# A change to a kernel

A Trainium2 kernel in Tile. Each change is traced through the code before it is run; then its result is given, and at the end why.

## The inputs

From the reference program:

~~~python
kernel_name = 'mk_conv_seq_d2_conv_nchw128_9ff37a'
~~~

The reference program's inputs, by name, type and shape:

~~~text
x: float32 [16, 128, 56, 56]
L0_conv_pos_w: float32 [128, 1, 3, 3]
L0_conv_pos_b: float32 [128]
L0_conv_ln1_g: float32 [128]
L0_conv_ln1_b: float32 [128]
L0_conv_qkv_w: float32 [128, 384]
L0_conv_qkv_b: float32 [384]
L0_conv_lepe_w: float32 [128, 1, 5, 5]
L0_conv_lepe_b: float32 [128]
L0_conv_wo_w: float32 [128, 128]
L0_conv_wo_b: float32 [128]
L0_conv_ln2_g: float32 [128]
L0_conv_ln2_b: float32 [128]
L0_conv_mlp_w1: float32 [128, 384]
L0_conv_mlp_b1: float32 [384]
L0_conv_mlp_w2: float32 [384, 128]
L0_conv_mlp_b2: float32 [128]
L1_conv_conv_w: float32 [128, 128, 3, 3]
L1_conv_conv_b: float32 [128]
L1_conv_gn_w: float32 [128]
L1_conv_gn_b: float32 [128]
L1_conv_in_proj_w: float32 [64, 16]
L1_conv_conv1d_w: float32 [32, 1, 4]
L1_conv_conv1d_b: float32 [32]
L1_conv_x_proj_w: float32 [33, 32]
L1_conv_dt_proj_w: float32 [32, 1]
L1_conv_dt_proj_b: float32 [32]
L1_conv_A_log: float32 [32, 16]
L1_conv_D: float32 [32]
L1_conv_out_proj_w: float32 [16, 32]
~~~

## The kernel

This version passes the check below. Parts that the changes do not touch are left out, as marked.

~~~python
from contextlib import ExitStack
import numpy as np
import concourse.bass as bass
import concourse.tile as tile
from concourse import mybir
from concourse._compat import with_exitstack
F32 = mybir.dt.float32
F32R = mybir.dt.float32r
U32 = mybir.dt.uint32
AF = mybir.ActivationFunctionType
ALU = mybir.AluOpType
AX = mybir.AxisListType
PSUM = bass.MemoryType.PSUM
P = 128
H = W = 56
HW = H * W
WIN = 7
NW = WIN * WIN
WP = 64
BLK = 448
NBLK = HW // BLK
UNITS = 13
HEADS = 4
HD = 32
TOPK = 4
SCALE = P ** -0.5
LN_EPS = 1e-6
GN_EPS = 1e-5
EXP_LN = "natural_log_exp_and_others"
ST = 5
STACK = 3
PS0 = 3
PS1 = 1
LEAD = 0.6
L0_WEIGHT = 200.0
SLOTS = ((0, 0), (0, 1), (0, 3), (1, 3))
ROUNDS = ((0, 0), (0, 1), (1, -1), (1, 1), (2, 0), (3, -1), (3, 1), (4, 0))
VW = W + 4
VR = 64
VN = 8 * VW + 4
VS = 1
_PERM = np.concatenate([np.arange(0, P, 2), np.arange(1, P, 2)])
def _vectors(cols):
    return np.ascontiguousarray(np.stack(cols, axis=1))
def _depthwise(w, taps):
    own = np.arange(32)
    out = np.zeros((len(taps[0]), 32, len(taps), 4, 32), np.float32)
    for r, slots in enumerate(taps):
        for s, tap in enumerate(slots):
            if tap is not None:
                for cb in range(4):
                    out[s, own, r, cb, own] = w[32 * cb : 32 * cb + 32, tap[0], tap[1]]
    return out.reshape(-1, len(taps), 4, 32)
def _taps3():
    return [[(s, r) for s in range(3)] for r in range(3)]
def _taps5():
    seen, taps = set(), []
    for oy, ox in ROUNDS:
        taps.append([])
        for sy, sx in SLOTS:
            tap = (oy + sy, ox + sx)
            new = tap not in seen and all(0 <= v < 5 for v in tap)
            seen |= {tap} if new else set()
            taps[-1].append(tap if new else None)
    assert len(seen) == 25
    return taps
def _layer0_arrays(w):
    c = np.ascontiguousarray
# ... lines 69 to 71 left out
    vec += [*w["qkv_b"].reshape(3, P), *w["mlp_b1"].reshape(3, P)]
    return {
        "a_pos": _depthwise(w["pos_w"][_PERM][:, 0], _taps3()),
        "a_lepe": _depthwise(w["lepe_w"][:, 0], _taps5()),
# ... lines 76 to 81 left out
def _layer0_constants():
    mean = np.full((P, P), 1.0 / P, np.float32)
    centre = np.zeros((P, 3, 3), np.float32)
    centre[:, 1, 1] = 1.0
    head = np.arange(P) // HD % 2
    return {
        "k_ident": np.eye(P, dtype=np.float32),
        "k_mean": mean,
        "k_centre": np.eye(P, dtype=np.float32) - mean,
        "k_res": _depthwise(centre, _taps3()),
        "k_head": np.stack([head == 0, head == 1], axis=1).astype(np.float32),
    }
def _layer1_arrays(w):
# ... lines 95 to 97 left out
    kern = w["conv1d_w"][:, 0, :]
    wx = np.zeros((8, 16, 8, 32), np.float32)
    kx = np.zeros((8, 16, 8, 32), np.float32)
    wz = np.zeros((8, 16, 8, 32), np.float32)
    for l in range(8):
        wz[l, :, l, :] = inp[32:].T
        for k in range(4):
            src = l - 3 + k
            if src >= 0:
                wx[src, :, l, :] = inp[:32].T
                kx[src, :, l, :] = kern[:, k][None, :]
    xp = w["x_proj_w"]
    wp = np.zeros((4, 32, 2, 4, 32), np.float32)
    wo = np.zeros((4, 32, 4, 16), np.float32)
    for l in range(4):
        wp[l, :, 0, l, :] = xp[0][:, None]
        wp[l, :, 1, l, :] = xp[1:].T
        wo[l, :, l, :] = w["out_proj_w"].T
    vec = [w["conv_b"][_PERM], w["gn_w"][_PERM], w["gn_b"][_PERM]]
    vec += [np.tile(w[k], 4) for k in ("conv1d_b", "dt_proj_b", "D")]
    row = np.concatenate([np.tile(w["dt_proj_w"][:, 0], 4), w["A_log"].reshape(-1)])
# ... lines 119 to 129 left out
def _layer1_constants():
    group = _PERM // 32
    gmask = (group[:, None] == group[None, :]).astype(np.float32) / 32.0
    own = np.zeros((4, 32, 32, 16), np.float32)
    for d in range(32):
        own[:, d, d] = 1.0
    return {"k_ident": np.eye(P, dtype=np.float32), "k_gmask": gmask, "k_own": own.reshape(P, 512)}
def _load(nc, pool, ap, name):
    t = pool.tile(list(ap.shape), F32, tag=name, name=name)
    nc.sync.dma_start(t, ap)
    return t
class ActOrder:
    def __init__(self, tc):
        self.tc = tc
        self.set, self.first, self.run = None, None, []
    def __call__(self, name, ins):
        if name != self.set:
            first = ins
            if name == "exp":
                first = self.tc.nc.scalar.preload_act_table_set(EXP_LN)
                self._after(ins, first)
            for other in self.run:
                self._after(first, other)
            self.set, self.first, self.run = name, first, []
        else:
            self._after(ins, self.first)
        self.run.append(ins)
    def _after(self, ins, other):
        self.tc.add_manual_dep(
            ins.ins, other.ins.name,
            mybir.DependencyInfo(mybir.DependencyClass.NoSync, mybir.DependencyReason.DATA),
            reason="table sets",
        )
class Layer0:
    def __init__(self, ctx, tc, act, x, t, x1):
        self.tc, self.nc, self.act, self.x1 = tc, tc.nc, act, x1
# ... lines 166 to 168 left out
        cst = ctx.enter_context(tc.tile_pool(name="l0c", bufs=1))
        self.w = ctx.enter_context(tc.tile_pool(name="l0w", bufs=1))
        self.ps = ctx.enter_context(tc.tile_pool(name="l0p", bufs=PS0, space=PSUM))
        self.dram = ctx.enter_context(tc.tile_pool(name="l0d", bufs=2, space=bass.MemoryType.DRAM))
        fix = ctx.enter_context(tc.tile_pool(name="l0f", bufs=1, space=bass.MemoryType.DRAM))
# ... lines 174 to 180 left out
        self.ident = _load(nc, cst, t["k_ident"], "ident0")
# ... lines 182 to 187 left out
        self.bias = bias = cst.tile([P, 6], F32, tag="bias", name="bias")
# ... lines 189 to 195 left out
        self.qsb = cst.tile([P, 2, 2], F32, tag="qsb", name="qsb")
        nc.vector.tensor_scalar_mul(self.qsb[:, 0, :], head, SCALE)
        nc.vector.tensor_scalar_mul(self.qsb[:, 1, :], self.qsb[:, 0, :], bias[:, 0:1])
        self.qk64 = cst.tile([P, 2], F32, tag="qk64", name="qk64")
        nc.vector.tensor_scalar_mul(self.qk64, bias[:, 0:2], float(WP))
        self.eps = cst.tile([P, 1], F32, tag="eps0", name="eps0")
        nc.vector.memset(self.eps, LN_EPS)
        self.vd = [fix.tile([P, VR, VW], F32, tag=f"vd{k}", name=f"vd{k}") for k in range(2)]
        with tc.tile_pool(name="l0i", bufs=1) as w1:
            res = _load(nc, w1, t["k_res"], "res_k")
            nc.vector.tensor_add(self.pos, self.pos, res)
            zero = w1.tile([P, 8, VW], F32, tag="zero", name="zero")
# ... lines 208 to 211 left out
        self.q = cst.tile([P, WIN, 2, 2, WP], F32, tag="q", name="q")
        nc.gpsimd.memset(self.q, 0.0)
        self.mlps = []
        self.done = set()
    def tile_ps(self, shape, name):
        return self.ps.tile(shape, F32, tag="a", name=name)
    def blk(self, tag, name, bufs=2):
        return self.w.tile([P, BLK], F32, tag=tag, name=name, bufs=bufs)
    def load(self, b, i):
        xs = self.w.tile([96, 4, 8, W], F32, tag="xs", name=f"xs_{b}_{i}", bufs=1)
# ... lines 222 to 269 left out
    def project(self, b, i, y, ysum, qd, kvd, vd):
# ... lines 271 to 275 left out
        q = self.w.tile([P, WIN, 2, WP], F32, tag="qkv", name=f"q_{n}", bufs=2)
        kv = self.w.tile([P, WIN, 2, WP], F32, tag="qkv", name=f"kv_{n}", bufs=2)
# ... lines 278 to 301 left out
    def route(self, b, ysum):
        nc = self.nc
        qk = self.w.tile([P, 2, NW], F32, tag="qk", name=f"qk_{b}")
# ... lines 305 to 310 left out
        logits = self.w.tile([NW, NW], F32, tag="logits", name=f"logits_{b}")
        nc.vector.tensor_copy(logits, pl)
        top = self.w.tile([NW, 8], F32, tag="top", name=f"top_{b}")
        ix = self.w.tile([NW, 8], U32, tag="ix", name=f"ix_{b}", bufs=2)
# ... lines 315 to 318 left out
    def queries(self, i, qd, k):
        for p in range(2):
            rows = slice(64 * p, 64 * p + 64)
            self.nc.sync.dma_start(self.q[rows, k, p], qd[rows, WIN * i + k.start : WIN * i + k.stop])
    def row_load(self, b, i, xhd, vd):
        nc = self.nc
        n = f"{b}_{i}"
        xh = self.blk("xh", f"xhr_{n}")
        nc.sync.dma_start(xh, xhd[:, i * BLK : (i + 1) * BLK])
        return xh, [self.shifted(b, i, 0, vd)]
    def shifted(self, b, i, half, vd):
        vs = self.w.tile([P, 4, VN], F32, tag="vs", name=f"vs_{b}_{i}_{half}", bufs=VS)
        flat = vd.rearrange("(cb j) r w -> j cb (r w)", cb=4)
        for s, (sy, sx) in enumerate(SLOTS):
            at = (8 * i + 4 * half + sy + 1) * VW + sx - 1
            self.nc.sync.dma_start(vs[32 * s : 32 * s + 32], flat[:, :, at : at + VN])
        return vs
# ... lines 336 to 349 left out
    def gather(self, n, w, kvd, ix):
        nc = self.nc
        sel = self.w.tile([P, 2, TOPK, WP], F32, tag="sel", name=f"sel_{n}", bufs=3)
        _, vs = nc.values_load_multi_w_load_instructions(
            ix[w : w + 1, 0:TOPK], engines=(mybir.EngineType.SP,), min_val=0, max_val=NW - 1,
            skip_runtime_bounds_check_because="the indices are at most 48",
        )
        for j in range(TOPK):
            nc.sync.dma_start(
                sel[:, :, j, :], kvd[:, bass.ds(vs[j], 1)].rearrange("c o s p -> c (o s) p")
            )
        return sel
    def scores(self, n, q, sel):
# ... lines 363 to 372 left out
        v = self.w.tile([P, 2, P], F32, tag="v", name=f"v_{n}", bufs=2)
        nc.scalar.copy(v, pv)
        st = self.w.tile([P, 3, 2], F32, tag="sst", name=f"sst_{n}", bufs=2)
        nc.vector.tensor_reduce(st[:, 0, :], ps, AX.X, ALU.max, negate=True)
        e = self.w.tile([P, 2, 256], F32, tag="e", name=f"e_{n}", bufs=2)
# ... lines 378 to 383 left out
    def attend(self, n, ps, e, v, lepe, out):
# ... lines 385 to 389 left out
        at = self.w.tile([P, 2, 2, P], F32, tag="att", name=f"att_{n}", bufs=2)
# ... lines 391 to 401 left out
    def row_end(self, b, i, o, xh):
        nc = self.nc
        n = f"{b}_{i}"
        pw = self.tile_ps([P, BLK], f"pw_{n}")
        nc.tensor.matmul(pw, lhsT=self.wo, rhs=o, start=True, stop=True)
        x2 = self.blk("x2", f"x2_{n}", 2)
        nc.vector.scalar_tensor_tensor(x2, pw, self.wo_b, xh, ALU.add, ALU.add)
        return x2
    def mlp(self, b, i, x2, y2):
# ... lines 411 to 413 left out
        hid = self.w.tile([P, 3, BLK], F32, tag="hid", name=f"hid_{n}")
# ... lines 415 to 424 left out
        self.done.add((b, i))
    def flush(self, count=9):
        now, self.mlps = self.mlps[:count], self.mlps[count:]
        for m in now:
            self.mlp(*m)
    def image(self, b):
        w = self.w
        qd = self.dram.tile([P, NW, 2, WP], F32, tag="qd", name=f"qd_{b}")
        kvd = self.dram.tile([P, NW, 2, WP], F32, tag="kvd", name=f"kvd_{b}")
        xhd = self.dram.tile([P, HW], F32, tag="xhd", name=f"xhd_{b}")
        vd = self.vd[b % 2]
        ysum = w.tile([P, NW], F32, tag="ysum", name=f"ysum_{b}", bufs=2)
        xh = {0: self.position(b, 0, self.load(b, 0), xhd)}
        yield 2
        y = {}
        for i in range(NBLK):
            if i + 1 < NBLK:
                xh[i + 1] = self.position(b, i + 1, self.load(b, i + 1), xhd)
                yield 2.5
            y = self.blk("y", f"y1_{b}_{i}", 1)
            self.normed(f"1_{b}_{i}", xh.pop(i), y, True)
            yield 1.5
            yield from self.project(b, i, y, ysum, qd, kvd, vd)
        ix = self.route(b, ysum)
        yield 1
        rows = {0: self.row_load(b, 0, xhd, vd)}
        self.queries(0, qd, slice(0, WIN))
        sels = {}
        for k in range(2):
            sels[k] = self.gather(f"{b}_{k}", k, kvd, ix)
        yield 1
        held = None
        tail = []
        for k in range(NW):
            i, c = divmod(k, WIN)
            n = f"{b}_{k}"
            if c == 0:
                xr, vs = rows.pop(i)
                le = self.blk("lepe", f"lepe_{b}_{i}", 1)
                o = self.blk("o", f"o_{b}_{i}")
                self.lepe(b, i, 0, vs[0], le)
                yield 3.3
                self.lepe(b, i, 1, self.shifted(b, i, 1, vd), le)
                yield 3.3
            if c == 3 and i + 1 < NBLK:
                rows[i + 1] = self.row_load(b, i + 1, xhd, vd)
            if k + 2 < NW:
                sels[k + 2] = self.gather(f"{b}_{k + 2}", k + 2, kvd, ix)
            sel = sels.pop(k)
            now = self.scores(n, self.q[:, c], sel)
            if c in (3, WIN - 1) and i + 1 < NBLK:
                self.queries(i + 1, qd, slice(0, 4) if c == 3 else slice(4, WIN))
            yield 1
            if held:
                self.attend(*held)
            if tail:
                tail.pop(0)()
            yield 1
            cut = slice(8 * c, 8 * c + 8)
            held = (
                n, *now, le.rearrange("c (r x) -> c r x", r=8)[:, :, cut],
# ... lines 486 to 490 left out
        for step in tail:
            yield 1
            step()
    def tail(self, b, i, o, xh):
        s = {}
        def first():
            s["x2"] = self.row_end(b, i, o, xh)
        def second():
            s["y2"] = self.blk("y2", f"y2_{b}_{i}", 2)
            self.normed(f"2_{b}_{i}", s["x2"], s["y2"], False)
        def third():
            self.mlps.append((b, i, s["x2"], s["y2"]))
        return [first, second, third]
    def run(self):
        for b in range(self.NB):
            yield from self.image(b)
class Unit:
    def __init__(self, b, u):
        self.b, self.u, self.n = b, u, f"{b}_{u}"
        self.T, self.S = (2, P) if u < UNITS - 1 else (1, 64)
        self.N = self.T * self.S
        self.at = 256 * u
class Layer1:
    def __init__(self, ctx, tc, act, x1, t, out, ident, need, between):
        self.tc, self.nc, self.act, self.x1 = tc, tc.nc, act, x1
        self.need, self.between, self.k = need, between, 0
        nc = tc.nc
        self.NB = out.shape[0]
        self.outv = out.rearrange("b (c two) h w -> b two c (h w)", two=2)
        cst = ctx.enter_context(tc.tile_pool(name="l1c", bufs=1))
        self.dram = ctx.enter_context(tc.tile_pool(name="l1d", bufs=2, space=bass.MemoryType.DRAM))
        self.ps_x = ctx.enter_context(tc.tile_pool(name="l1px", bufs=2, space=PSUM))
        self.ps = ctx.enter_context(tc.tile_pool(name="l1pg", bufs=PS1, space=PSUM))
        self.conv = _load(nc, cst, t["b_conv"], "conv")
        self.wx = wx = _load(nc, cst, t["b_wx"], "wx")
        self.wz = _load(nc, cst, t["b_wz"], "wz")
        wp = _load(nc, cst, t["b_wp"], "wp")
        self.wo = _load(nc, cst, t["b_wo"], "wo1")
        vec = _load(nc, cst, t["b_vec"], "vec1")
        self.ident = ident
        self.gmask = _load(nc, cst, t["k_gmask"], "gmask")
        self.conv_b, self.gn_w, self.gn_b, self.c1_b, self.dt_b, self.d_w = (
            vec[:, i : i + 1] for i in range(6)
        )
        self.amat = amat = cst.tile([P, 512], F32R, tag="amat", name="amat")
        self.wp = wp.rearrange("p (k x) -> p k x", k=2)
        with tc.tile_pool(name="l1i", bufs=1) as w1:
            kx = _load(nc, w1, t["b_kx"], "kx")
            row = _load(nc, w1, t["b_row"], "row1")
            own = _load(nc, w1, t["k_own"], "own")
            nc.vector.tensor_mul(wx, wx, kx)
            nc.vector.tensor_mul(wp[:, 0:P], wp[:, 0:P], row[:, 0:P])
            full = row[:, P:]
            act(full, full, AF.Exp, "exp")
            nc.vector.scalar_tensor_tensor(full, full, -1.0, own, ALU.mult, ALU.mult)
            high = w1.tile([P, 512], F32R, tag="ahigh", name="ahigh")
            nc.vector.tensor_copy(high, full)
            for piece in range(4):
                rows = slice(32 * piece, 32 * piece + 32)
                if piece % 2 == 0:
                    nc.vector.tensor_copy(amat[rows], full[rows])
                else:
                    nc.vector.tensor_sub(amat[rows], full[rows], high[rows].bitcast(F32))
        self.w = ctx.enter_context(tc.tile_pool(name="l1w", bufs=1))
    def tile_ps(self, shape, name):
        return self.ps.tile(shape, F32, tag="g", name=name)
    def convolve(self, b, i, yd):
        nc = self.nc
        n = f"{b}_{i}"
        self.need(b, min(i + 1, NBLK - 1))
        top, end = max(8 * i - 1, 0), min(8 * i + 9, H)
        xb = self.w.tile([P, 10, W], F32, tag="xb", name=f"xb_{n}", bufs=2)
        nc.sync.dma_start(
            xb[:, 0 : end - top], self.x1[b][:, top * W : end * W].rearrange("c (h w) -> c h w", w=W)
        )
        pc = self.tile_ps([P, 8, W], f"pc_{n}")
        taps = [4] + [k for k in range(9) if k != 4]
        for k in taps:
            dy, dx = divmod(k, 3)
            r0, r1 = max(0, 1 - dy - 8 * i), min(8, H + 1 - dy - 8 * i)
            c0, c1 = max(0, 1 - dx), min(W, W + 1 - dx)
            y0 = 8 * i + r0 + dy - 1 - top
            nc.tensor.matmul(
                pc[:, r0:r1, c0:c1],
                lhsT=self.conv[:, k, :],
                rhs=xb[:, y0 : y0 + r1 - r0, c0 + dx - 1 : c1 + dx - 1],
                start=(k == 4),
                stop=(k == taps[-1]),
            )
        yb = self.w.tile([P, BLK], F32, tag="yb", name=f"yb_{n}", bufs=1)
        nc.scalar.activation(yb, pc.rearrange("p h w -> p (h w)"), AF.Identity, bias=self.conv_b)
        nc.sync.dma_start(yd[:, i * BLK : (i + 1) * BLK], yb)
    def tokens(self, s, yd):
        nc = self.nc
        ysl = self.w.tile([P, 256], F32, tag="ysl", name=f"ysl_{s.n}", bufs=2)
        pt = self.tile_ps([P, 256], f"pt_{s.n}")
        if s.T == 2:
            nc.sync.dma_start(ysl[0:64], yd[0:64, s.at : s.at + 256])
            nc.sync.dma_start(ysl[64:P], yd[64:P, s.at + 64 : s.at + 320])
            for i in range(2):
                nc.tensor.transpose(pt[:, P * i : P * i + P], ysl[:, P * i : P * i + P], self.ident)
        else:
            nc.sync.dma_start(ysl[0:64, 0:64], yd[0:64, s.at : HW])
            nc.sync.dma_start(ysl[0:64, 64:P], yd[64:P, 0:64])
            nc.tensor.transpose(pt[:, 0:64], ysl[0:64, 0:P], self.ident[0:64, 0:64])
        seq = self.w.tile([P, 256], F32, tag="seq", name=f"seq_{s.n}", bufs=2)
        nc.scalar.copy(seq[:, 0 : s.N], pt[:, 0 : s.N])
        s.xt = self.w.tile([P, 2, 256], F32, tag="xt", name=f"xt_{s.n}", bufs=4)[:, :, 0 : s.N]
        s.zs = self.w.tile([P, 2, 256], F32, tag="zs", name=f"zs_{s.n}", bufs=4)[:, :, 0 : s.N]
        for to, w in ((s.xt, self.wx), (s.zs, self.wz)):
            px = self.tile_ps([P, 2, 256], f"px_{s.n}")[:, :, 0 : s.N]
            for h in range(2):
                nc.tensor.matmul(
                    px[:, h], lhsT=w[:, h * P : (h + 1) * P], rhs=seq[:, 0 : s.N], start=True, stop=True
                )
            if w is self.wx:
                self.act(to, px, AF.Silu, "silu", bias=self.c1_b)
            else:
                self.act(to, px, AF.Silu, "silu")
    def steps(self, s):
        nc, act = self.nc, self.act
        def tmp(tag, dtype=F32):
            self.k += 1
            return self.w.tile([P, 2, 256], dtype, tag=tag, name=f"{tag}_{s.n}_{self.k}")[:, :, 0 : s.N]
        pv = self.tile_ps([P, 2, 256], f"pv_{s.n}")[:, :, 0 : s.N]
        for h in range(2):
            nc.tensor.matmul(pv[:, h], lhsT=self.wp[:, 0], rhs=s.xt[:, h], start=True, stop=True)
        e, r, q, dt = tmp("se"), tmp("sr"), tmp("sq1"), tmp("dt")
        nc.scalar.activation(e, pv, AF.Abs, bias=self.dt_b)
        nc.scalar.activation(r, pv, AF.Relu, bias=self.dt_b)
        yield
        act(e, e, AF.Exp, "exp", scale=-1.0)
        nc.vector.tensor_scalar(q, e, 1.0, -1.0, ALU.add, ALU.add)
        act(dt, q, AF.Ln, "exp", bias=1.0)
        nc.gpsimd.tensor_add(r, r, e)
        yield
        nc.vector.tensor_sub(dt, dt, q)
        nc.vector.tensor_add(dt, dt, r)
        hi, lo = tmp("sr", F32R), tmp("sq1", F32R)
        nc.scalar.copy(hi, dt)
        nc.vector.tensor_sub(lo, dt, hi.bitcast(F32))
        parts = self.dram.tile([2, 32, 8, 256], F32, tag="parts", name=f"parts_{s.n}")
        s.stack = [
            self.w.tile([P, 4, 256], F32R, tag="stack", name=f"stack_{s.n}_{h}", bufs=STACK) for h in range(2)
        ]
        for k, part in enumerate((hi, lo)):
            for l4 in range(4):
                nc.sync.dma_start(
                    parts[k].rearrange("d (h l) n -> l d h n", h=2)[l4, :, :, 0 : s.N],
                    part[32 * l4 : 32 * l4 + 32].bitcast(F32),
                )
        for h in range(2):
            l0 = 1 - h
            for piece in range(4):
                nc.sync.dma_start(
                    s.stack[h][32 * piece : 32 * piece + 32, l0:, 0 : s.N].bitcast(F32),
                    parts[piece // 2][:, 4 * h + l0 : 4 * h + 4, 0 : s.N],
                )
        yield
        dx = tmp("se")
        nc.vector.tensor_mul(dx, dt, s.xt)
        s.dbc = self.w.tile([P, 8, s.T, 64], F32, tag="dbc", name=f"dbc_{s.n}", bufs=2)
        for i in range(s.T):
            pd = self.tile_ps([P, 2, 2, P], f"pd_{s.n}_{i}")[0 : s.S]
            cols = slice(s.S * i, s.S * i + s.S)
            for h in range(2):
                nc.tensor.transpose(pd[:, 0, h], dx[:, h, cols], self.ident)
                nc.tensor.matmul(pd[:, 1, h], lhsT=s.xt[:, h, cols], rhs=self.wp[:, 1], start=True, stop=True)
            nc.scalar.copy(
                s.dbc[0 : s.S, :, i, :].rearrange("p l (k d) -> p k l d", k=2),
                pd.rearrange("p k h (l d) -> p k (h l) d", d=32),
            )
            yield
    def column(self, s, l0, l1, kind):
        v = s.dbc[0 : s.S, l0:l1].rearrange("p l t x -> p (l t) x")
        k = (l1 - l0) * s.T
        if kind == 0:
            return v[:, :, 0:32].unsqueeze(3).to_broadcast([s.S, k, 32, 16])
        return v[:, :, 16 + 16 * kind : 32 + 16 * kind].unsqueeze(2).to_broadcast([s.S, k, 32, 16])
    def inputs(self, s, lp):
        st = self.w.tile([P, 2, s.T, 512], F32, tag="st", name=f"st_{s.n}_{lp}", bufs=ST)
        k = 2 if lp < 3 else 1
        v = st[0 : s.S, 0:k].rearrange("p l t (d s) -> p (l t) d s", s=16)
        self.nc.gpsimd.tensor_mul(v, self.column(s, 2 * lp, 2 * lp + k, 0), self.column(s, 2 * lp, 2 * lp + k, 1))
        s.st[lp] = st
    def advance(self, s, l):
        nc = self.nc
        rows = slice(0, s.S)
        px = self.ps_x.tile([P, 2, 512], F32, tag="x", name=f"pa_{s.n}_{l}")[rows, 0 : s.T]
        for i in range(s.T):
            nc.tensor.matmul(
                px[:, i], lhsT=s.stack[l // 4][:, l % 4, s.S * i : s.S * i + s.S], rhs=self.amat, start=True, stop=True
            )
        self.act(px, px, AF.Exp, "exp")
        before = s.st[(l - 1) // 2][rows, (l - 1) % 2]
        now = s.st[l // 2][rows, l % 2]
        if l < 7:
            nc.vector.tensor_mul(px, px, before)
            nc.vector.tensor_add(now, px, now)
        else:
            nc.vector.tensor_mul(now, px, before)
    def weigh(self, s, lp):
        l0 = 1 if lp == 0 else 0
        v = s.st[lp][0 : s.S, l0:2]
        v4 = v.rearrange("p l t (d s) -> p (l t) d s", s=16)
        self.nc.gpsimd.tensor_mul(v4, v4, self.column(s, 2 * lp + l0, 2 * lp + 2, 2))
        if s.ys is None:
            s.ys = self.w.tile([P, s.T, 8, 32], F32, tag="ys", name=f"ys_{s.n}", bufs=2)
        self.nc.vector.tensor_reduce(
            s.ys[0 : s.S, :, 2 * lp + l0 : 2 * lp + 2].rearrange("p t l d -> p l t d"),
            v.rearrange("p l t (d s) -> p l t d s", s=16), AX.X, ALU.add,
        )
    def ends(self, s):
        nc = self.nc
        ends = s.dbc[0 : s.S].rearrange("p l t x -> p l (t x)")[:, 0:8:7].rearrange("p l (t x) -> p l t x", t=s.T)
        dot = self.w.tile([P, 2, s.T, 16], F32, tag="dot", name=f"dot_{s.n}")[0 : s.S]
        sm = self.w.tile([P, 2, s.T], F32, tag="sm", name=f"sm_{s.n}")[0 : s.S]
        yo = self.w.tile([P, 2, s.T, 32], F32, tag="yo", name=f"yo_{s.n}")[0 : s.S]
        nc.vector.tensor_mul(dot, ends[:, :, :, 32:48], ends[:, :, :, 48:64])
        nc.vector.tensor_reduce(sm, dot, AX.X, ALU.add)
        nc.vector.tensor_mul(yo, ends[:, :, :, 0:32], sm.unsqueeze(3).to_broadcast([s.S, 2, s.T, 32]))
        ys = s.ys[0 : s.S]
        nc.scalar.copy(ys[:, :, 0], yo[:, 0])
        nc.vector.tensor_add(ys[:, :, 7], ys[:, :, 7], yo[:, 1])
    def gate(self, s):
        nc = self.nc
        py = self.tile_ps([P, 2, 256], f"py_{s.n}")[:, :, 0 : s.N]
        for i in range(s.T):
            for h in range(2):
                nc.tensor.transpose(
                    py[:, h, s.S * i : s.S * i + s.S],
                    s.ys[0 : s.S, i, 4 * h : 4 * h + 4].rearrange("p l d -> p (l d)"),
                    self.ident[0 : s.S, 0 : s.S],
                )
        nc.vector.scalar_tensor_tensor(py, s.xt, self.d_w, py, ALU.mult, ALU.add)
        s.ym = self.w.tile([P, 2, 256], F32, tag="ym", name=f"ym_{s.n}", bufs=1)[:, :, 0 : s.N]
        nc.vector.tensor_mul(s.ym, py, s.zs)
    def output(self, s, xrd, stats):
        nc = self.nc
        po = self.tile_ps([P, 256], f"po_{s.n}")
        if s.T == 2:
            for i in range(2):
                for h in range(2):
                    c = P * i + 64 * h
                    nc.tensor.matmul(
                        po[:, c : c + 64], lhsT=s.ym[:, h, P * i : P * i + P], rhs=self.wo, start=True, stop=True
                    )
        else:
            for h in range(2):
                nc.tensor.matmul(
                    po[64 * h : 64 * h + 64, 0:64], lhsT=s.ym[:, h], rhs=self.wo, start=True, stop=True
                )
        n = 256 if s.T == 2 else 64
        xo = self.w.tile([P, 256], F32, tag="xo", name=f"xo_{s.n}", bufs=2)[:, 0:n]
        nc.scalar.copy(xo, po[:, 0:n])
        nc.vector.bn_stats(stats[:, s.u, :], xo)
        nc.sync.dma_start(xrd[:, s.at : s.at + n], xo)
    def moments(self, b, stats):
        nc, act = self.nc, self.act
        mv = self.w.tile([P, 2], F32, tag="mv", name=f"mv_{b}")
        nc.vector.bn_aggr(mv, stats)
        pm = self.tile_ps([P, 2], f"pm_{b}")
        nc.tensor.matmul(pm[:, 0:1], lhsT=self.gmask, rhs=mv[:, 0:1], start=True, stop=True)
        gst = self.w.tile([P, 6], F32, tag="gst", name=f"gst_{b}", bufs=2)
        nc.vector.tensor_copy(gst[:, 0:1], pm[:, 0:1])
        nc.vector.tensor_sub(gst[:, 1:2], mv[:, 0:1], gst[:, 0:1])
        nc.vector.tensor_mul(gst[:, 1:2], gst[:, 1:2], gst[:, 1:2])
        nc.vector.tensor_add(gst[:, 1:2], gst[:, 1:2], mv[:, 1:2])
        pv = self.tile_ps([P, 2], f"pvr_{b}")
        nc.tensor.matmul(pv[:, 0:1], lhsT=self.gmask, rhs=gst[:, 1:2], start=True, stop=True)
        v, r, u = gst[:, 2:3], gst[:, 3:4], gst[:, 1:2]
        nc.vector.tensor_scalar_add(v, pv[:, 0:1], GN_EPS)
        act(r, v, AF.Ln, "exp")
        act(r, r, AF.Exp, "exp", scale=-0.5)
        nc.vector.tensor_mul(u, v, r)
        nc.vector.tensor_mul(u, u, r)
        nc.vector.tensor_scalar(u, u, -0.5, 1.5, ALU.mult, ALU.add)
        nc.vector.tensor_mul(r, r, u)
        nc.vector.tensor_mul(gst[:, 4:5], gst[:, 3:4], self.gn_w)
        nc.vector.tensor_mul(gst[:, 5:6], gst[:, 0:1], gst[:, 4:5])
        nc.vector.tensor_sub(gst[:, 5:6], self.gn_b, gst[:, 5:6])
        return gst
    def normalise(self, b, xrd, gst):
        nc = self.nc
        for i in range(NBLK):
            blk = slice(i * BLK, (i + 1) * BLK)
            lo, hi = i * BLK + 64, min((i + 1) * BLK + 64, HW)
            xn = self.w.tile([P, BLK], F32, tag="xn", name=f"xn_{b}_{i}", bufs=2)
            nc.sync.dma_start(xn, xrd[:, blk])
            res = self.w.tile([P, BLK], F32, tag="res", name=f"res_{b}_{i}", bufs=1)
            nc.sync.dma_start(res[0:64], self.x1[b][0:64, blk])
            nc.sync.dma_start(res[64:P, 0 : hi - lo], self.x1[b][64:P, lo:hi])
            if hi - lo < BLK:
                nc.sync.dma_start(res[64:P, hi - lo : BLK], self.x1[b][64:P, 0:64])
            self.act(xn, xn, AF.Silu, "silu", bias=gst[:, 5:6], scale=gst[:, 4:5])
            nc.gpsimd.tensor_add(xn, xn, res)
            nc.sync.dma_start(self.outv[b, 0][:, blk], xn[0:64])
            nc.sync.dma_start(self.outv[b, 1][:, lo:hi], xn[64:P, 0 : hi - lo])
            if hi - lo < BLK:
                nc.sync.dma_start(self.outv[b, 1][:, 0:64], xn[64:P, hi - lo : BLK])
    def run(self):
        units = [Unit(b, u) for b in range(self.NB) for u in range(UNITS)]
        yd, rows, xrd, stats, ready = {}, {}, {}, {}, []
        def tokens(at):
            for s in units[at : at + 2]:
                if s.b not in yd:
                    yd[s.b] = self.dram.tile([P, HW], F32, tag="yd", name=f"yd_{s.b}")
                    rows[s.b] = 0
                upto = NBLK if s.T == 1 else min(NBLK, -(-(s.at + 320) // BLK))
                while rows[s.b] < upto:
                    self.convolve(s.b, rows[s.b], yd[s.b])
                    rows[s.b] += 1
                    yield
            for s in units[at : at + 2]:
                self.tokens(s, yd[s.b])
                yield
            while ready:
                self.normalise(*ready.pop(0))
            self.between()
        def all_of(gen):
            for _ in gen:
                pass
        all_of(tokens(0))
        all_of(self.steps(units[0]))
        units[0].st, units[0].ys = {}, None
        for lp in range(2):
            self.inputs(units[0], lp)
        for at, s in enumerate(units):
            nxt = units[at + 1] if at + 1 < len(units) else None
            prev = units[at - 1] if at else None
            if s.u == 0:
                xrd[s.b] = self.dram.tile([P, HW], F32, tag="xrd", name=f"xrd_{s.b}")
                stats[s.b] = self.w.tile([P, UNITS, 6], F32, tag="stats", name=f"stats_{s.b}", bufs=2)
            todo = self.steps(nxt) if nxt else iter(())
            ahead = tokens(at + 2) if at % 2 == 0 and at + 2 < len(units) else iter(())
            for l in range(1, 8):
                if l in (1, 2):
                    self.inputs(s, l + 1)
                self.advance(s, l)
                yield 1
                if l % 2 == 0:
                    self.weigh(s, l // 2 - 1)
                if prev:
                    if l == 1:
                        self.ends(prev)
                    if l == 2:
                        self.gate(prev)
                    if l == 3:
                        self.output(prev, xrd[prev.b], stats[prev.b])
                    if l == 4 and prev.u == UNITS - 1:
                        ready.append((prev.b, xrd[prev.b], self.moments(prev.b, stats[prev.b])))
                next(todo, None)
                if l >= 4:
                    next(ahead, None)
                if nxt and l >= 6:
                    if l == 6:
                        all_of(todo)
                        nxt.st, nxt.ys = {}, None
                    self.inputs(nxt, l - 6)
            all_of(ahead)
            self.weigh(s, 3)
        self.ends(s)
        self.gate(s)
        self.output(s, xrd[s.b], stats[s.b])
        self.normalise(s.b, xrd[s.b], self.moments(s.b, stats[s.b]))
@with_exitstack
def network(ctx: ExitStack, tc: tile.TileContext, t, out):
    nc = tc.nc
    NB = out.shape[0]
    order = ActOrder(tc)
    def act(out, in_, func, table, **kw):
        order(table, nc.scalar.activation(out, in_, func, **kw))
    dram = ctx.enter_context(tc.tile_pool(name="dram", bufs=1, space=bass.MemoryType.DRAM))
    x1 = [dram.tile([P, HW], F32, tag=f"x1_{b}", name=f"x1_{b}") for b in range(NB)]
    l0 = Layer0(ctx, tc, act, t["x"], t, x1)
    first = l0.run()
    def need(b, i):
        while (b, i) not in l0.done:
            if l0.mlps:
                l0.flush(1)
            elif next(first, None) is None:
                l0.flush()
    l1 = Layer1(ctx, tc, act, x1, t, out, l0.ident, need, lambda: l0.flush(2))
    second = l1.run()
    done0 = done1 = 0.0
    while True:
        if done0 < done1 + LEAD:
            w = next(first, None)
            if w is None:
                done0 = float("inf")
            else:
                done0 += w / L0_WEIGHT
        else:
            if next(second, None) is None:
                break
            done1 += 1.0 / (7 * UNITS)
def kernel(**inputs):
    import concourse.bacc as bacc
    from concourse.bass_utils import run_bass_kernel_spmd
    x = np.ascontiguousarray(inputs["x"])
    layer = [
        {k[8:]: np.asarray(v) for k, v in inputs.items() if k.startswith(f"L{i}_conv_")} for i in range(2)
    ]
    arrays = {
# ... lines 895 to 902 left out
    for name, a in arrays.items():
        t[name] = nc.dram_tensor(name, a.shape, mybir.dt.from_np(a.dtype), kind="ExternalInput").ap()
    out = nc.dram_tensor("out", x.shape, F32, kind="ExternalOutput").ap()
    with tile.TileContext(nc) as tc:
        network(tc, t, out)
    r = run_bass_kernel_spmd(nc, [arrays], core_ids=[0])
    return r.results[0]["out"]
~~~

## The check

Each version is built for the chip and then run in the instruction-level simulator with its race detector on. The run must end, and the outputs must be finite and agree with the reference within bounds. A version can fail by a data race, a semaphore race, a deadlock, NaN or inf, wrong values, a read of memory that it has not written, or a refusal by the build. The simulator fills memory that was never written with NaN and refuses most reads of bytes that still belong to an earlier tile. Tile gives a tile its slot at its first write; tiles of one tag take their slots in the order in which the code first writes them, while other ready work may be reordered; a deadlock over slots is found when the kernel is built.

## Change 1, to the kernel above

~~~diff
--- before.py
+++ after.py
@@ -30,6 +30,7 @@
 ST = 5
 STACK = 3
 PS0 = 3
+AHEAD = 30
 PS1 = 1
 LEAD = 0.6
 L0_WEIGHT = 200.0
@@ -532,6 +533,8 @@
         self.conv_b, self.gn_w, self.gn_b, self.c1_b, self.dt_b, self.d_w = (
             vec[:, i : i + 1] for i in range(6)
         )
+        self.c1_n = cst.tile([P, 1], F32, tag="c1_n", name="c1_n")
+        nc.vector.tensor_scalar_mul(self.c1_n, self.c1_b, -1.0)
         self.amat = amat = cst.tile([P, 512], F32R, tag="amat", name="amat")
         self.wp = wp.rearrange("p (k x) -> p k x", k=2)
         with tc.tile_pool(name="l1i", bufs=1) as w1:
@@ -595,8 +598,8 @@
             nc.tensor.transpose(pt[:, 0:64], ysl[0:64, 0:P], self.ident[0:64, 0:64])
         seq = self.w.tile([P, 256], F32, tag="seq", name=f"seq_{s.n}", bufs=2)
         nc.scalar.copy(seq[:, 0 : s.N], pt[:, 0 : s.N])
-        s.xt = self.w.tile([P, 2, 256], F32, tag="xt", name=f"xt_{s.n}", bufs=4)[:, :, 0 : s.N]
-        s.zs = self.w.tile([P, 2, 256], F32, tag="zs", name=f"zs_{s.n}", bufs=4)[:, :, 0 : s.N]
+        s.xt = self.w.tile([P, 2, 256], F32, tag="xt", name=f"xt_{s.n}", bufs=3)[:, :, 0 : s.N]
+        s.zs = self.w.tile([P, 2, 256], F32, tag="zs", name=f"zs_{s.n}", bufs=3)[:, :, 0 : s.N]
         for to, w in ((s.xt, self.wx), (s.zs, self.wz)):
             px = self.tile_ps([P, 2, 256], f"px_{s.n}")[:, :, 0 : s.N]
             for h in range(2):
@@ -604,9 +607,15 @@
                     px[:, h], lhsT=w[:, h * P : (h + 1) * P], rhs=seq[:, 0 : s.N], start=True, stop=True
                 )
             if w is self.wx:
-                self.act(to, px, AF.Silu, "silu", bias=self.c1_b)
+                self.act(to, px, AF.Exp, "exp", scale=-1.0, bias=self.c1_n)
             else:
-                self.act(to, px, AF.Silu, "silu")
+                self.act(to, px, AF.Exp, "exp", scale=-1.0)
+            self.act(to, to, AF.Ln, "exp", bias=1.0)
+            self.act(to, to, AF.Exp, "exp", scale=-1.0)
+            if w is self.wx:
+                nc.vector.scalar_tensor_tensor(to, px, self.c1_b, to, ALU.add, ALU.mult)
+            else:
+                nc.vector.tensor_mul(to, px, to)
     def steps(self, s):
         nc, act = self.nc, self.act
         def tmp(tag, dtype=F32):
@@ -618,37 +627,31 @@
         e, r, q, dt = tmp("se"), tmp("sr"), tmp("sq1"), tmp("dt")
         nc.scalar.activation(e, pv, AF.Abs, bias=self.dt_b)
         nc.scalar.activation(r, pv, AF.Relu, bias=self.dt_b)
-        yield
         act(e, e, AF.Exp, "exp", scale=-1.0)
         nc.vector.tensor_scalar(q, e, 1.0, -1.0, ALU.add, ALU.add)
         act(dt, q, AF.Ln, "exp", bias=1.0)
         nc.gpsimd.tensor_add(r, r, e)
-        yield
         nc.vector.tensor_sub(dt, dt, q)
         nc.vector.tensor_add(dt, dt, r)
         hi, lo = tmp("sr", F32R), tmp("sq1", F32R)
         nc.scalar.copy(hi, dt)
         nc.vector.tensor_sub(lo, dt, hi.bitcast(F32))
-        parts = self.dram.tile([2, 32, 8, 256], F32, tag="parts", name=f"parts_{s.n}")
+        parts = self.dram.tile([2, P, 2, 256], F32, tag="parts", name=f"parts_{s.n}")
         s.stack = [
             self.w.tile([P, 4, 256], F32R, tag="stack", name=f"stack_{s.n}_{h}", bufs=STACK) for h in range(2)
         ]
         for k, part in enumerate((hi, lo)):
-            for l4 in range(4):
-                nc.sync.dma_start(
-                    parts[k].rearrange("d (h l) n -> l d h n", h=2)[l4, :, :, 0 : s.N],
-                    part[32 * l4 : 32 * l4 + 32].bitcast(F32),
-                )
+            nc.sync.dma_start(parts[k, :, :, 0 : s.N], part.bitcast(F32))
         for h in range(2):
             l0 = 1 - h
             for piece in range(4):
                 nc.sync.dma_start(
                     s.stack[h][32 * piece : 32 * piece + 32, l0:, 0 : s.N].bitcast(F32),
-                    parts[piece // 2][:, 4 * h + l0 : 4 * h + 4, 0 : s.N],
+                    parts[piece // 2].rearrange("(l d) h n -> d h l n", d=32)[:, h, l0:, 0 : s.N],
                 )
-        yield
         dx = tmp("se")
         nc.vector.tensor_mul(dx, dt, s.xt)
+        yield
         s.dbc = self.w.tile([P, 8, s.T, 64], F32, tag="dbc", name=f"dbc_{s.n}", bufs=2)
         for i in range(s.T):
             pd = self.tile_ps([P, 2, 2, P], f"pd_{s.n}_{i}")[0 : s.S]
@@ -660,7 +663,6 @@
                 s.dbc[0 : s.S, :, i, :].rearrange("p l (k d) -> p k l d", k=2),
                 pd.rearrange("p k h (l d) -> p k (h l) d", d=32),
             )
-            yield
     def column(self, s, l0, l1, kind):
         v = s.dbc[0 : s.S, l0:l1].rearrange("p l t x -> p (l t) x")
         k = (l1 - l0) * s.T
@@ -674,6 +676,9 @@
         self.nc.gpsimd.tensor_mul(v, self.column(s, 2 * lp, 2 * lp + k, 0), self.column(s, 2 * lp, 2 * lp + k, 1))
         s.st[lp] = st
     def advance(self, s, l):
+        with self.tc.high_priority(offset=AHEAD):
+            self._advance(s, l)
+    def _advance(self, s, l):
         nc = self.nc
         rows = slice(0, s.S)
         px = self.ps_x.tile([P, 2, 512], F32, tag="x", name=f"pa_{s.n}_{l}")[rows, 0 : s.T]
@@ -741,7 +746,7 @@
                     po[64 * h : 64 * h + 64, 0:64], lhsT=s.ym[:, h], rhs=self.wo, start=True, stop=True
                 )
         n = 256 if s.T == 2 else 64
-        xo = self.w.tile([P, 256], F32, tag="xo", name=f"xo_{s.n}", bufs=2)[:, 0:n]
+        xo = self.w.tile([P, 256], F32, tag="xo", name=f"xo_{s.n}", bufs=1)[:, 0:n]
         nc.scalar.copy(xo, po[:, 0:n])
         nc.vector.bn_stats(stats[:, s.u, :], xo)
         nc.sync.dma_start(xrd[:, s.at : s.at + n], xo)
@@ -770,27 +775,34 @@
         nc.vector.tensor_mul(gst[:, 5:6], gst[:, 0:1], gst[:, 4:5])
         nc.vector.tensor_sub(gst[:, 5:6], self.gn_b, gst[:, 5:6])
         return gst
-    def normalise(self, b, xrd, gst):
-        nc = self.nc
-        for i in range(NBLK):
-            blk = slice(i * BLK, (i + 1) * BLK)
-            lo, hi = i * BLK + 64, min((i + 1) * BLK + 64, HW)
-            xn = self.w.tile([P, BLK], F32, tag="xn", name=f"xn_{b}_{i}", bufs=2)
-            nc.sync.dma_start(xn, xrd[:, blk])
-            res = self.w.tile([P, BLK], F32, tag="res", name=f"res_{b}_{i}", bufs=1)
-            nc.sync.dma_start(res[0:64], self.x1[b][0:64, blk])
-            nc.sync.dma_start(res[64:P, 0 : hi - lo], self.x1[b][64:P, lo:hi])
-            if hi - lo < BLK:
-                nc.sync.dma_start(res[64:P, hi - lo : BLK], self.x1[b][64:P, 0:64])
-            self.act(xn, xn, AF.Silu, "silu", bias=gst[:, 5:6], scale=gst[:, 4:5])
-            nc.gpsimd.tensor_add(xn, xn, res)
-            nc.sync.dma_start(self.outv[b, 0][:, blk], xn[0:64])
-            nc.sync.dma_start(self.outv[b, 1][:, lo:hi], xn[64:P, 0 : hi - lo])
-            if hi - lo < BLK:
-                nc.sync.dma_start(self.outv[b, 1][:, 0:64], xn[64:P, hi - lo : BLK])
+    def fetch(self, b, i, xrd, gst):
+        nc = self.nc
+        blk = slice(i * BLK, (i + 1) * BLK)
+        lo, hi = i * BLK + 64, min((i + 1) * BLK + 64, HW)
+        xn = self.w.tile([P, BLK], F32, tag="xn", name=f"xn_{b}_{i}", bufs=2)
+        nc.sync.dma_start(xn, xrd[:, blk])
+        res = self.w.tile([P, BLK], F32, tag="res", name=f"res_{b}_{i}", bufs=2)
+        nc.sync.dma_start(res[0:64], self.x1[b][0:64, blk])
+        nc.sync.dma_start(res[64:P, 0 : hi - lo], self.x1[b][64:P, lo:hi])
+        if hi - lo < BLK:
+            nc.sync.dma_start(res[64:P, hi - lo : BLK], self.x1[b][64:P, 0:64])
+        return b, blk, lo, hi, xn, res, gst
+    def normalise(self, b, blk, lo, hi, xn, res, gst):
+        nc = self.nc
+        sg = self.w.tile([P, BLK], F32, tag="sg", name=f"sg_{b}_{blk.start}", bufs=1)
+        nc.scalar.activation(xn, xn, AF.Identity, bias=gst[:, 5:6], scale=gst[:, 4:5])
+        self.act(sg, xn, AF.Exp, "exp", scale=-1.0)
+        self.act(sg, sg, AF.Ln, "exp", bias=1.0)
+        self.act(sg, sg, AF.Exp, "exp", scale=-1.0)
+        nc.gpsimd.tensor_mul(xn, xn, sg)
+        nc.gpsimd.tensor_add(xn, xn, res)
+        nc.sync.dma_start(self.outv[b, 0][:, blk], xn[0:64])
+        nc.sync.dma_start(self.outv[b, 1][:, lo:hi], xn[64:P, 0 : hi - lo])
+        if hi - lo < BLK:
+            nc.sync.dma_start(self.outv[b, 1][:, 0:64], xn[64:P, hi - lo : BLK])
     def run(self):
         units = [Unit(b, u) for b in range(self.NB) for u in range(UNITS)]
-        yd, rows, xrd, stats, ready = {}, {}, {}, {}, []
+        yd, rows, xrd, stats, ready, fetched = {}, {}, {}, {}, [], []
         def tokens(at):
             for s in units[at : at + 2]:
                 if s.b not in yd:
@@ -804,9 +816,11 @@
             for s in units[at : at + 2]:
                 self.tokens(s, yd[s.b])
                 yield
-            while ready:
-                self.normalise(*ready.pop(0))
+            for f in fetched:
+                self.normalise(*f)
             self.between()
+            fetched[:] = [self.fetch(*r) for r in ready[:2]]
+            del ready[:2]
         def all_of(gen):
             for _ in gen:
                 pass
@@ -828,31 +842,38 @@
                     self.inputs(s, l + 1)
                 self.advance(s, l)
                 yield 1
+                if l == 1:
+                    next(todo, None)
+                    if prev:
+                        self.ends(prev)
+                if l == 2 and prev:
+                    self.gate(prev)
                 if l % 2 == 0:
                     self.weigh(s, l // 2 - 1)
-                if prev:
-                    if l == 1:
-                        self.ends(prev)
-                    if l == 2:
-                        self.gate(prev)
-                    if l == 3:
+                if l == 3:
+                    if prev:
                         self.output(prev, xrd[prev.b], stats[prev.b])
-                    if l == 4 and prev.u == UNITS - 1:
-                        ready.append((prev.b, xrd[prev.b], self.moments(prev.b, stats[prev.b])))
-                next(todo, None)
+                    all_of(todo)
+                    if nxt:
+                        nxt.st, nxt.ys = {}, None
+                if l == 4 and prev and prev.u == UNITS - 1:
+                    gst = self.moments(prev.b, stats[prev.b])
+                    ready += [(prev.b, i, xrd[prev.b], gst) for i in range(NBLK)]
+                if nxt and l in (4, 6):
+                    self.inputs(nxt, (l - 4) // 2)
                 if l >= 4:
                     next(ahead, None)
-                if nxt and l >= 6:
-                    if l == 6:
-                        all_of(todo)
-                        nxt.st, nxt.ys = {}, None
-                    self.inputs(nxt, l - 6)
             all_of(ahead)
             self.weigh(s, 3)
         self.ends(s)
         self.gate(s)
         self.output(s, xrd[s.b], stats[s.b])
-        self.normalise(s.b, xrd[s.b], self.moments(s.b, stats[s.b]))
+        gst = self.moments(s.b, stats[s.b])
+        ready += [(s.b, i, xrd[s.b], gst) for i in range(NBLK)]
+        for f in fetched:
+            self.normalise(*f)
+        for r in ready:
+            self.normalise(*self.fetch(*r))
 @with_exitstack
 def network(ctx: ExitStack, tc: tile.TileContext, t, out):
     nc = tc.nc
@@ -903,7 +924,7 @@
     for name, a in arrays.items():
         t[name] = nc.dram_tensor(name, a.shape, mybir.dt.from_np(a.dtype), kind="ExternalInput").ap()
     out = nc.dram_tensor("out", x.shape, F32, kind="ExternalOutput").ap()
-    with tile.TileContext(nc) as tc:
+    with tile.TileContext(nc, schedule_with_timeline_sim=True) as tc:
         network(tc, t, out)
     r = run_bass_kernel_spmd(nc, [arrays], core_ids=[0])
     return r.results[0]["out"]
~~~

### Trace

1. Inventory of the diff, in its order.
- `AHEAD = 30` is a new constant, used by `high_priority` around `_advance`.
- `c1_n` is a new [128,1] constant, the negated `c1_b`.
- `xt` and `zs`, tags of pool `l1w`, go from `bufs=4` to `bufs=3`.
- SiLU in `tokens` becomes Exp, Ln, Exp and a Vector product. `px` (PSUM tag `g`) is now read again by the product.
- `steps` loses yields. `parts` becomes [2,128,2,256], with one store per half and rearranged loads.
- `advance` is wrapped in a priority block.
- `xo` goes to `bufs=1`.
- `normalise` splits into `fetch` and `normalise`. `res` gets two slots, and `sg` is new with one.
- `run` gains a `fetched` list, moves the calls of `steps`, `ends`, `inputs` and `moments`, and drains at the end.
- The TileContext gets `schedule_with_timeline_sim=True`.

2. `c1_n`: `tensor_scalar_mul` writes it in `__init__` from `c1_b`, a column of the loaded `vec`. The first reader is the Exp in `tokens`, whose argument is -px - c1_b, the negative of px + c1_b. The writer comes before the reader and the shape is [128,1].

3. The new SiLU: `to` = exp(-z), then ln(1 + to), then exp(-to), which is the sigmoid of z. The last op multiplies by px + c1_b, or by px for `zs`. Each Vector op takes one tensor from PSUM (`px`) and one from SBUF (`to`), which is within the one-PSUM-input rule in the Trainium skill (PSUM). The formula is right. The consequence for slots is that `px` stays live until the Vector product, and the product comes after the first write of `to`.

4. Slots of `xt`: how many are live at once? `all_of(tokens(0))` writes xt_0 and xt_1. In unit 0 (at=0), `ahead = tokens(at + 2)` covers `units[2:4]`, advanced by `next(ahead, None)` at l=4..7 and drained by `all_of(ahead)` before unit 1 begins. So xt_2 and xt_3 are both traced during unit 0.
The last reader of xt_0 is `gate`: `scalar_tensor_tensor(py, s.xt, self.d_w, py, ...)`. It is called as `if l == 2 and prev: self.gate(prev)`, so for unit 0 it is traced in unit 1 at l=2. The readers of xt_1 and xt_2 in their own gates come later still.
With three slots, xt_0, xt_1 and xt_2 fill them and xt_3 needs a release. The earliest release is xt_0's, after gate(0). With four slots xt_3 had its own, and by at=2 gates 0 and 1 were already traced before xt_4 and xt_5 were needed.

5. Does gate(0), later in the code, simply run earlier? Other ready work may be reordered, so being traced later does not by itself stop it. What matters is whether gate(0) needs something that xt_3's producer holds.
- In `tokens`, `px = self.tile_ps(...)` is tag `g` of `self.ps`, with `bufs=PS1`, and `PS1 = 1`.
- For unit 3, the matmuls write px_3, which takes the only `g` slot.
- The next instruction is `self.act(to, px, AF.Exp, ...)`, the first write of xt_3. It needs an `xt` slot.
- px_3 is released only after that Exp and the later Vector product.
- gate(0) starts with `py = self.tile_ps([P, 2, 256], f"py_{s.n}")`, also tag `g`. It is traced after px_3, and tiles of one tag are first written in code order.

6. The chain: xt_3 waits for the release of xt_0. That needs the Vector op of gate(0), which needs the transposes into py_0. They need the `g` slot after px_3, and px_3 needs the Exp into xt_3. This is a cycle. Could another `xt` slot free itself first? xt_1 is read by gate(1), traced in unit 2, and xt_2 by gate(2). Both need `g` tiles later than py_0, so no slot frees. Could px_3 be released without the Exp? No, both of its readers touch xt_3.
`zs` has the same count: zs_0 is read in `tensor_mul(s.ym, py, s.zs)` of the same gate.

7. Does `high_priority` or the timeline option remove the cycle? `_advance` uses `ps_x` tag `x` and touches neither `g` nor `xt`. A priority orders ready instructions only, and the Exp and py_0's transposes are both not ready. The option's name speaks of scheduling, and nothing printed shows it adding a slot.

8. `steps` and the stack: with STACK=3, units 0's two tiles plus stack_1_0 fill the tag, and stack_1_1 waits for stack_0_0, last read in advance l=3. The loads for stack_1_1 are now traced after advance l=1. advance l=2 and l=3 need `x`, `amat` and st tiles, none held by those loads, so this closes. `dbc` has two slots; unit 2's dbc is written at l=3 of unit 1, after ends(0) at l=1.

9. `parts`: the partition index is 32*l + d. The store writes [128,2,N], and `"(l d) h n -> d h l n"` with `[:, h, l0:]` gives [32, 4-l0, N]. This matches the stack slice: 4 columns for h=0 would need l0=0, while `l0 = 1 - h` gives 1 there and 0 for h=1. Both sides use the same l0, so the shapes agree.

10. `st` with ST=5: at l=4 the live tiles are s.st1..3 and nxt.st0, since st0's weigh was at l=2. At l=6 nxt.st1 joins after `weigh(s, 1)` at l=4. That fits.

11. `fetch`/`normalise`: at most two tuples are in `fetched`, matching two slots each of `xn` and `res`. They are normalised before the next fetch. The GpSimd ops there use SBUF tiles only. The final loops fetch and normalise one at a time, so two slots suffice. `xo` with one slot is released by its own store and `bn_stats`, with no later `g` tile between.

12. Weighing: the numeric rewrites, `parts` and the normalise split all close. The `xt`/`zs` reduction against `PS1 = 1` forms a cycle that arises at unit 3 on every schedule, since it rests on the one `g` slot and on first-write order. It would be found while the kernel is built, before any value is computed. The forecast is a deadlock over slots.

Verdict before the run: it deadlocks (chance of passing: 4 in 100).

### Result

The version deadlocked.

~~~text
DeadlockException: Deadlock detected!
Tile xs_1_1_4381 (needed by I-4382, InstDMACopy from kernel.py::232) is waiting for a slot of tag 'xs' of pool 'l0w' (bufs=1); all of that tag's slots are held by xs_1_0_4347.
Tile res_0_2_10044 (needed by I-10045, InstDMACopy from kernel.py::785) is waiting for a slot of tag 'res' of pool 'l1w' (bufs=2); all of that tag's slots are held by res_0_0_9126, res_0_1_9131.
Tile px_0_3_2975 (needed by I-2976, InstMatmult from kernel.py::606) is waiting for a slot of tag 'g' of pool 'l1pg' (bufs=1); all of that tag's slots are held by px_0_3_2968.
Tile xt_0_3_2966 (needed by I-2971, InstActivation from kernel.py::883) is waiting for a slot of tag 'xt' of pool 'l1w' (bufs=3); all of that tag's slots are held by xt_0_0_2164, xt_0_1_2189, xt_0_2_2887.
Tile sel_0_45_3930 (needed by I-3940, InstDMACopy from kernel.py::359) is waiting for a slot of tag 'sel' of pool 'l0w' (bufs=3); all of that tag's slots are held by sel_0_42_3563, sel_0_43_3625, sel_0_44_3881.
If the tiles on a line above must be live at the same time, raise bufs= for their tag or give some of them another tag.
  line 927, in kernel: with tile.TileContext(nc, schedule_with_timeline_sim=True) as tc:
~~~

## Trying a fix

Steps 4 to 6 found it: xt_0_3 waits behind xt_0_0, xt_0_1 and xt_0_2 at `bufs=3`, while gate(0) needs the one `g` slot behind px_0_3. A repair must trace tokens(u+2) after gate(u-1); one unit per turn does so without the SBUF of fourth slots.

~~~diff
--- before.py
+++ after.py
@@ -805,5 +805,5 @@
         yd, rows, xrd, stats, ready, fetched = {}, {}, {}, {}, [], []
         def tokens(at):
-            for s in units[at : at + 2]:
+            for s in units[at : at + 1]:
                 if s.b not in yd:
                     yd[s.b] = self.dram.tile([P, HW], F32, tag="yd", name=f"yd_{s.b}")
@@ -814,5 +814,5 @@
                     rows[s.b] += 1
                     yield
-            for s in units[at : at + 2]:
+            for s in units[at : at + 1]:
                 self.tokens(s, yd[s.b])
                 yield
@@ -826,4 +826,5 @@
                 pass
         all_of(tokens(0))
+        all_of(tokens(1))
         all_of(self.steps(units[0]))
         units[0].st, units[0].ys = {}, None
@@ -837,5 +838,5 @@
                 stats[s.b] = self.w.tile([P, UNITS, 6], F32, tag="stats", name=f"stats_{s.b}", bufs=2)
             todo = self.steps(nxt) if nxt else iter(())
-            ahead = tokens(at + 2) if at % 2 == 0 and at + 2 < len(units) else iter(())
+            ahead = tokens(at + 2) if at + 2 < len(units) else iter(())
             for l in range(1, 8):
                 if l in (1, 2):
~~~

In unit u, gate(u-1) is traced at l=2 and tokens(u+2) from l=4, so only units u, u+1 and u+2 hold `xt` and `zs` when the new tiles are written: three slots suffice, and every release precedes px in the order of `g`. No pool grows. The new risk is that `between` and the fetches run every unit, which shifts Layer0's flushes; a second slot cycle hidden so far is possible but seems less likely. Chance of passing: 77 in 100.

The patched version passed the check.

The run confirms that per-unit `tokens` lifts the deadlock, and the values agree; the patched version was not run on a chip. It cures the fault and covers `zs` too. "A repair must trace tokens(u+2) after gate(u-1)" is too strong: fourth slots for both `xt` and `zs` also break this cycle, their space untested. Given up are tokens in pairs and `between` at alternate units.

## Why change 1 failed

The deciding rule is among the stated Tile rules: tiles of one tag are first written in code order, so a reader that still needs the one slot of that tag cannot overtake a writer that already holds it. Before the change, `bufs=4` protected these lines, since unit 3 had its own `xt` and `zs` slots and could release `px` without waiting for a gate.

On a chip. The build stops while the instructions are being ordered, so no program exists and nothing reaches a chip.

The trace in hindsight. Steps 4 to 6 decided it, and they hold. Step 7 rested partly on a guess about the scheduling option; the result settles that the option does not lift the cycle. `zs` (step 6) has the same count but is not named in the message, as the activation into `zs` reads px_0_3_2975, which itself waits for the one `g` slot held by px_0_3_2968. The value arguments of steps 2, 3 and 9 were not tested by the failing version; the patched version keeps those lines and passes.

To carry over. When a change lowers `bufs` of a tag whose tiles are traced ahead, count the tiles written before the oldest one's last reader is traced, then check whether that reader needs a slot of another tag (here a single PSUM slot) that the waiting writer's input already holds.
